# A change to a kernel

A Trainium2 kernel in raw Bass. Each change is traced through the code before it is run; then its result is given, and at the end why.

## The inputs

The reference program's inputs, by name, type and shape:

~~~text
dense_ctx: float32 [2048, 16]
ids: int32 [2048, 32]
tbl_0: float32 [12500, 16]
tbl_1: float32 [1000, 16]
tbl_2: float32 [1250, 16]
tbl_3: float32 [1000, 16]
tbl_4: float32 [1000, 16]
tbl_5: float32 [12500, 16]
tbl_6: float32 [1250, 16]
tbl_7: float32 [125000, 16]
tbl_8: float32 [125000, 16]
tbl_9: float32 [12500, 16]
tbl_10: float32 [12500, 16]
tbl_11: float32 [1000, 16]
tbl_12: float32 [1250, 16]
tbl_13: float32 [125000, 16]
tbl_14: float32 [1250, 16]
tbl_15: float32 [125000, 16]
tbl_16: float32 [1250, 16]
tbl_17: float32 [125000, 16]
tbl_18: float32 [1000, 16]
tbl_19: float32 [1250, 16]
tbl_20: float32 [1250, 16]
tbl_21: float32 [1250, 16]
tbl_22: float32 [1250, 16]
tbl_23: float32 [1000, 16]
tbl_24: float32 [1000, 16]
tbl_25: float32 [1250, 16]
tbl_26: float32 [12500, 16]
tbl_27: float32 [125000, 16]
tbl_28: float32 [12500, 16]
tbl_29: float32 [125000, 16]
tbl_30: float32 [125000, 16]
tbl_31: float32 [125000, 16]
W_top1: float32 [512, 512]
b_top1: float32 [512]
W_top2: float32 [512, 256]
b_top2: float32 [256]
W_top3: float32 [256, 1]
~~~

## The kernel

This version passes the check below.

~~~python
from contextlib import ExitStack
import concourse.bass as bass
from concourse import mybir
P = 128
B, F, D = 2048, 32, 16
N_DENSE, H1, H2 = 16, 512, 256
N_PAIRS = F * (F - 1) // 2
TILES = B // P
CHUNKS = (N_PAIRS + N_DENSE) // P
LAST = N_PAIRS - (CHUNKS - 1) * P
F32 = mybir.dt.float32
BF16 = mybir.dt.bfloat16
F16 = mybir.dt.float16
I32 = mybir.dt.int32
ALU = mybir.AluOpType
ACT = mybir.ActivationFunctionType
AX = mybir.AxisListType
VOCABS = [12500, 1000, 1250, 1000, 1000, 12500, 1250, 125000, 125000, 12500, 12500, 1000, 1250, 125000, 1250, 125000,
          1250, 125000, 1000, 1250, 1250, 1250, 1250, 1000, 1000, 1250, 12500, 125000, 12500, 125000, 125000, 125000]
SMALL = [f for f in range(F) if VOCABS[f] == 1250] + [f for f in range(F) if VOCABS[f] == 1000]
LARGE = [f for f in range(F) if f not in SMALL]
FIELDS = SMALL + LARGE
S = len(SMALL)
TENS = sum(VOCABS[f] == 1250 for f in SMALL)
EIGHTS = S - TENS
ROWS = 125
CANDS = [VOCABS[f] // ROWS for f in SMALL]
CAND_AT = [sum(CANDS[:i]) for i in range(S + 1)]
N_CANDS = CAND_AT[S]
SLOTS = max(CANDS)
FAR = -2.0 ** 126
ROUNDS = [(0, 3), (3, 3), (6, 2), (8, 2), (10, 4), (14, 3)]
PARTS = 3
SUB = 16
EVEN = ROWS // 16 * 16
STRETCHES = [(0, 9), (9, 8)]
TURNED = 4
GROUPS = [7, 5, 3]
GROUP_AT = [S + sum(GROUPS[:g]) for g in range(len(GROUPS) + 1)]
RUN = 5
SHIFTS = (S - 1) // 2
CIRCLES = [(GROUPS[0] - 1) // 2, (GROUPS[1] - 1) // 2, 0]
SMALL_PLACE = SHIFTS
PLACES = [SHIFTS + GROUP_AT[g] + sum(CIRCLES[:g + 1]) for g in range(len(GROUPS))]
N_PLACES = SHIFTS + F + sum(CIRCLES)
PAIR_AT = [0, S * SHIFTS]
for g_, n_ in enumerate(GROUPS):
    PAIR_AT.append(PAIR_AT[-1] + n_ * GROUP_AT[g_])
    PAIR_AT.append(PAIR_AT[-1] + n_ * (n_ - 1) // 2)
TURN_SUMS = 3
SUM_AT = TURN_SUMS * P
N_SUMS = N_PAIRS - SUM_AT
LAST_PIECES = [(1, 0, 3), (1, 3, 2), (2, 0, 1), (2, 1, 1), (2, 2, 1)]
def mlp_input_rows():
    rows = []
    def pair(i, j):
        a, b = sorted((FIELDS[i], FIELDS[j]))
        rows.append(a * (2 * F - a - 1) // 2 + b - a - 1)
    for k in range(SHIFTS, 0, -1):
        for i in range(S):
            pair(i, (i - k) % S)
    for a, n, circle in zip(GROUP_AT, GROUPS, CIRCLES):
        for j in range(a, a + n):
            for i in range(a):
                pair(j, i)
        if circle:
            for k in range(circle, 0, -1):
                for i in range(n):
                    pair(a + i, a + (i - k) % n)
        else:
            for k in range(1, n):
                for i in range(n - k):
                    pair(a + i, a + i + k)
    assert sorted(rows) == list(range(N_PAIRS))
    return rows + list(range(N_PAIRS, N_PAIRS + N_DENSE))
def runs_of(fields):
    runs = []
    for pos, f in enumerate(fields):
        if runs and runs[-1][1] + runs[-1][2] == f:
            runs[-1][2] += 1
        else:
            runs.append([pos, f, 1])
    return runs
def dlrm_tower(nc, dense, ids, small_ids, ids_dram, tables, w1, b1, w2, b2, w3, out):
    with ExitStack() as ctx:
        def sb(name, shape, dt=F32):
            return ctx.enter_context(nc.sbuf_tensor(name, shape, dt))
        def sem(name):
            return ctx.enter_context(nc.semaphore(name))
        emb = sb("emb", [P, TILES, N_PLACES * D])
        idx = sb("idx", [P, TILES, F], I32)
        tab = sb("tab", [ROWS, N_CANDS * D])
        parts = sb("parts", [ROWS, PARTS, N_CANDS * D], BF16)
        ids_flat = sb("ids_flat", [P, S, SUB], I32)
        groups_int = sb("groups_int", [P, S, SUB], I32)
        groups_f16 = sb("groups_f16", [P, S, SUB], F16)
        gids = sb("gids", [P, 2, S * P], F16)
        distance = sb("distance", [ROWS, S * P], BF16)
        onehot = sb("onehot", [ROWS, 2, S, P], BF16)
        row_int = sb("row_int", [P, 1], I32)
        row = sb("row", [P, 1])
        minus_row = sb("minus_row", [P, 1])
        row_ten_int = sb("row_ten_int", [P, 1], I32)
        row_ten = sb("row_ten", [P, 1])
        one = sb("one", [P, 1])
        scrap = sb("scrap", [P, 1])
        cand_int = sb("cand_int", [P, SLOTS], I32)
        field_int = sb("field_int", [P, TENS, SLOTS], I32)
        place_int = sb("place_int", [P, TENS * SLOTS], I32)
        same_field = sb("same_field", [P, TENS * SLOTS])
        same_place = sb("same_place", [P, TENS * SLOTS])
        others = sb("others", [P, TENS * SLOTS], BF16)
        far_ten = sb("far_ten", [P, TENS * D * SLOTS], BF16)
        far_eight = sb("far_eight", [P, EIGHTS * D * CANDS[TENS]], BF16)
        tenth = sb("tenth", [P, TILES, F], I32)
        of_ten = sb("of_ten", [P, TILES, F])
        of_eight = sb("of_eight", [P, TILES, F], I32)
        mask = sb("mask", [P, TILES, S * SLOTS], BF16)
        named_ten = sb("named_ten", [P, B], BF16)
        named_eight = sb("named_eight", [P, B], BF16)
        prod = sb("prod", [P, N_PAIRS * D])
        z_last = sb("z_last", [P, 2, (CHUNKS - TURN_SUMS) * P])
        zT = sb("zT", [P, 2, CHUNKS, P])
        h1T = sb("h1T", [P, H1 // P, P])
        h2T = sb("h2T", [P, H2 // P, P])
        y = sb("y", [1, B])
        w1_sb = sb("w1_sb", [P, CHUNKS, H1])
        w2_sb = sb("w2_sb", [P, H1 // P, H2])
        w3_sb = sb("w3_sb", [P, H2 // P])
        b1_sb = sb("b1_sb", [P, H1 // P])
        b2_sb = sb("b2_sb", [P, H2 // P])
        ident = sb("ident", [P, P])
        ident_bf = sb("ident_bf", [P, P], BF16)
        bank = ctx.enter_context(nc.psum_tensor("bank", [P, 8, 512], F32))
        Z_BANK, E_BANK, H1_BANK, H2_BANK, LOOK_BANK = 0, 2, 3, 5, 6
        Y_COL = 2 * P
        END_H1_BANK, END_H2_BANK = (3, 4, 6, 7), (5, 0)
        CAND_BANK, CAND_COL = 3, 400
        WAKE_BANK, WAKES = 5, 12
        TURN_BANK = [(6, 7), (3, 4), (5, 3), (4, 5)]
        first_ids_loaded = sem("first_ids_loaded")
        ids_loaded = sem("ids_loaded")
        flat_loaded = sem("flat_loaded")
        w_loaded = sem("w_loaded")
        dense_loaded = [sem(f"dense_loaded{i}") for i in range(2)]
        ident_zeroed = sem("ident_zeroed")
        ident_ready = sem("ident_ready")
        ident_bf_ready = sem("ident_bf_ready")
        iotas_made = sem("iotas_made")
        ones_made = sem("ones_made")
        consts_made = sem("consts_made")
        row_steps = sem("row_steps")
        others_steps = sem("others_steps")
        groups_steps = sem("groups_steps")
        groups_stored = sem("groups_stored")
        gids_loaded = [sem(f"gids_loaded{i}") for i in range(2)]
        cand_steps = sem("cand_steps")
        masks_made = sem("masks_made")
        awake = sem("awake")
        mask_turned = sem("mask_turned")
        named_made = sem("named_made")
        tab_loaded = [sem(f"tab_loaded{i}") for i in range(len(ROUNDS))]
        tab_copied = sem("tab_copied")
        first_rest = sem("first_rest")
        second_part = sem("second_part")
        parts_made = sem("parts_made")
        first_onehot = sem("first_onehot")
        distance_made = sem("distance_made")
        onehot_made = sem("onehot_made")
        looked = sem("looked")
        picked = sem("picked")
        wrapped = sem("wrapped")
        landed = [[sem(f"landed{g}_{i}") for i in range(2)] for g in range(len(GROUPS))]
        last_landed = [sem(f"last_landed{i}") for i in range(len(LAST_PIECES))]
        e_copied = sem("e_copied")
        made = sem("made")
        last_made = sem("last_made")
        summed = sem("summed")
        z_summed = sem("z_summed")
        z_copied = sem("z_copied")
        h1_ready = sem("h1_ready")
        h1_done = sem("h1_done")
        h1_end = sem("h1_end")
        h2_ready = sem("h2_ready")
        h2_done = sem("h2_done")
        h2_end = sem("h2_end")
        y_ready = sem("y_ready")
        y_copied = sem("y_copied")
        stored = sem("stored")
        dense_v = dense.rearrange("(t p) m -> p t m", p=P)
        scratch = ids_dram[0:1, :, :].rearrange("k f b -> (k f b)")
        def cols_of(r):
            first, n = ROUNDS[r]
            return slice(CAND_AT[first] * D, CAND_AT[first + n] * D)
        def width_of(r):
            first, n = ROUNDS[r]
            return (CAND_AT[first + n] - CAND_AT[first]) * D
        def emb_at(t, place, n):
            return emb[:, bass.ds(t, 1), place * D:(place + n) * D]
        def strided(a, dims):
            return bass.AP(tensor=a.tensor, offset=a.offset, ap=[a.ap[0]] + dims)
        SMALL_STEP, GROUP0_STEP, CIRCLE0_STEP, GROUP1_STEP, CIRCLE1_STEP, BANK_STEP, LAST_STEP = range(7)
        GROUP_STEPS = [GROUP0_STEP, GROUP1_STEP, BANK_STEP]
        STEPS = 7
        COPIES = 3
        LAST_TILE = TILES - 1
        def steps_done(t, step):
            return STEPS * t + step + 1
        def copies_done(t, copy):
            return COPIES * t + copy + 1
        def chunks_done(t, c):
            return CHUNKS * t + c + 1
        SUMS = 2
        def sums_done(t, k):
            return SUMS * t + k + 1
        def rounds_done(t, r):
            return len(ROUNDS) * t + r + 1
        def stretches_done(t, k):
            return len(STRETCHES) * (t - 1) + k + 1
        block = ctx.enter_context(nc.Block())
        def load_tables(eng, r, skip=0, count=None):
            first, n = ROUNDS[r]
            for i in range(first + skip, first + (count or n)):
                rows = tables[SMALL[i]].rearrange("(p x) d -> p (x d)", x=CANDS[i])
                at = slice(CAND_AT[i] * D, CAND_AT[i + 1] * D)
                eng.dma_start(tab[0:EVEN, at], rows[0:EVEN, :]).then_inc(tab_loaded[r], 16)
                eng.dma_start(tab[EVEN:ROWS, at], rows[EVEN:ROWS, :]).then_inc(tab_loaded[r], 16)
        @block.sync
        def _(sp):
            sp.dma_start(ids_flat[:], small_ids.rearrange("f (p n) -> p f n", n=SUB)).then_inc(flat_loaded, 16)
            load_tables(sp, 0)
            def load_gids(t):
                sp.dma_start(gids[:, t % 2, :], scratch[t * S * P:(t + 1) * S * P].rearrange("(o x) -> o x", o=1)
                             .to_broadcast([P, S * P])).then_inc(gids_loaded[t % 2], 16)
            def load_dense(t):
                sp.dma_start(z_last[:, t % 2, N_SUMS:N_SUMS + N_DENSE], dense_v[:, t, :]
                             ).then_inc(dense_loaded[t % 2], 16)
            sp.wait_ge(groups_steps, 4)
            sp.dma_start(scratch.rearrange("(p x) -> p x", p=P), groups_f16[:].rearrange("p f n -> p (f n)")
                         ).then_inc(groups_stored, 16)
            load_tables(sp, 2)
            load_tables(sp, 4, 0, 2)
            sp.wait_ge(groups_stored, 16)
            load_gids(0)
            load_tables(sp, 4, 2)
            load_tables(sp, 5)
            load_gids(1)
            load_dense(0)
            load_dense(1)
            sp.dma_start(w1_sb[:], w1.rearrange("(c p) n -> p c n", p=P)).then_inc(w_loaded, 16)
            sp.dma_start(w2_sb[:], w2.rearrange("(c p) n -> p c n", p=P)).then_inc(w_loaded, 16)
            sp.dma_start(w3_sb[:], w3).then_inc(w_loaded, 16)
            sp.dma_start(b1_sb[:], b1).then_inc(w_loaded, 16)
            sp.dma_start(b2_sb[:], b2).then_inc(w_loaded, 16)
            sp.wait_ge(first_onehot, 1)
            load_gids(2)
            for t in range(2, TILES):
                if t + 1 < TILES:
                    sp.wait_ge(distance_made, stretches_done(t - 1, len(STRETCHES) - 1))
                    load_gids(t + 1)
                sp.wait_ge(summed, chunks_done(t - 2, CHUNKS - 1))
                load_dense(t)
            out_row = out.rearrange("b o -> o b")
            sp.wait_ge(y_copied, TILES)
            sp.dma_start(out_row[:, 0:LAST_TILE * P], y[:, 0:LAST_TILE * P]).then_inc(stored, 16)
            sp.wait_ge(y_copied, TILES + 1)
            sp.dma_start(out_row[:, LAST_TILE * P:B], y[:, LAST_TILE * P:B]).then_inc(stored, 16)
            sp.wait_ge(stored, 32)
        @block.gpsimd
        def _(pool):
            nc.gpsimd.iota(row_int[:], pattern=[[1, 1]], base=0, channel_multiplier=1).then_inc(iotas_made, 1)
            nc.gpsimd.iota(cand_int[:], pattern=[[1, SLOTS]], base=0, channel_multiplier=0).then_inc(iotas_made, 1)
            nc.gpsimd.iota(field_int[:], pattern=[[1, TENS], [0, SLOTS]], base=0, channel_multiplier=0
                           ).then_inc(iotas_made, 1)
            nc.gpsimd.iota(place_int[:], pattern=[[1, TENS * SLOTS]], base=0, channel_multiplier=0
                           ).then_inc(iotas_made, 1)
            nc.gpsimd.memset(ident[:], 0.0).then_inc(ident_zeroed, 1)
            pool.wait_ge(ident_zeroed, 1)
            nc.gpsimd.affine_select(out=ident[:], in_=ident[:], compare_op=ALU.not_equal, fill=1.0, base=0,
                                    pattern=[[-1, P]], channel_multiplier=1).then_inc(ident_ready, 1)
            pool.wait_ge(first_ids_loaded, 16)
            for t in range(TILES):
                if t == 1:
                    pool.wait_ge(ids_loaded, 16)
                for g, n in enumerate(GROUPS):
                    if t >= 2:
                        pool.wait_ge(made, steps_done(t - 2, GROUP_STEPS[g]))
                    for i in range(n):
                        f = FIELDS[GROUP_AT[g] + i]
                        at = (PLACES[g] + i) * D
                        done = landed[g][t % 2]
                        if t == LAST_TILE:
                            for k, (group, first, count) in enumerate(LAST_PIECES):
                                if group == g and first <= i < first + count:
                                    done = last_landed[k]
                        nc.gpsimd.indirect_dma_start(
                            emb[:, t, at:at + D], None, tables[f],
                            bass.IndirectOffsetOnAxis(ap=idx[:, t, f:f + 1], axis=0)
                        ).then_inc(done, 16)
                        place = GROUP_AT[g] + i - S
                        if t < LAST_TILE and place % RUN == RUN - 1:
                            pool.wait_ge(done, 16 * (t // 2 * n + i + 1))
        @block.vector
        def _(dve):
            nc.vector.memset(one[:], 1.0).then_inc(ones_made, 1)
            nc.vector.memset(y[:, 0:1], 0.0).then_inc(y_copied, 1)
            nc.vector.memset(y[:, 1:2], 0.0).then_inc(h1_done, 2)
            dve.wait_ge(iotas_made, 4)
            nc.vector.tensor_copy(row[:], row_int[:]).then_inc(row_steps, 1)
            nc.vector.tensor_scalar(minus_row[:], row_int[:], -1.0, None, ALU.mult).then_inc(consts_made, 1)
            nc.vector.tensor_copy(bank[:, CAND_BANK, CAND_COL:CAND_COL + SLOTS], cand_int[:]).then_inc(consts_made, 1)
            nc.vector.tensor_scalar(row_ten_int[:], row_int[:], 6554, None, ALU.mult).then_inc(row_steps, 1)
            dve.wait_ge(row_steps, 2)
            nc.vector.tensor_scalar(row_ten_int[:], row_ten_int[:], 16, None, ALU.logical_shift_right
                                    ).then_inc(row_steps, 1)
            dve.wait_ge(row_steps, 3)
            nc.vector.tensor_copy(row_ten[:], row_ten_int[:]).then_inc(row_steps, 1)
            dve.wait_ge(row_steps, 4)
            nc.vector.tensor_scalar(same_field[:], field_int[:].rearrange("p f c -> p (f c)"), row_ten[:], FAR,
                                    ALU.is_equal, ALU.mult).then_inc(others_steps, 1)
            nc.vector.tensor_scalar(same_place[:], place_int[:], row[:], -FAR, ALU.is_equal, ALU.mult
                                    ).then_inc(others_steps, 1)
            dve.wait_ge(others_steps, 2)
            nc.vector.tensor_tensor(others[:], same_field[:], same_place[:], ALU.add).then_inc(others_steps, 1)
            dve.wait_ge(others_steps, 3)
            for far, fields, n in ((far_ten, TENS, SLOTS), (far_eight, EIGHTS, CANDS[TENS])):
                nc.vector.tensor_copy(far[:].rearrange("p (f d c) -> p f d c", d=D, c=n),
                                      strided(others[:], [[SLOTS, fields], [0, D], [1, n]])).then_inc(others_steps, 1)
            dve.wait_ge(ident_ready, 1)
            nc.vector.tensor_copy(ident_bf[:], ident[:]).then_inc(ident_bf_ready, 1)
            dve.wait_ge(flat_loaded, 16)
            nc.vector.tensor_scalar(groups_int[:, 0:TENS, :], ids_flat[:, 0:TENS, :], 6554, None, ALU.mult
                                    ).then_inc(groups_steps, 1)
            nc.vector.tensor_scalar(groups_int[:, TENS:S, :], ids_flat[:, TENS:S, :], 3, None,
                                    ALU.logical_shift_right).then_inc(groups_steps, 1)
            dve.wait_ge(groups_steps, 2)
            nc.vector.tensor_scalar(groups_int[:, 0:TENS, :], groups_int[:, 0:TENS, :], 16, None,
                                    ALU.logical_shift_right).then_inc(groups_steps, 1)
            dve.wait_ge(groups_steps, 3)
            nc.vector.tensor_copy(groups_f16[:], groups_int[:]).then_inc(groups_steps, 1)
            def candidates(first, end, steps):
                tiles = slice(first, end)
                nc.vector.tensor_scalar(tenth[:, tiles, :], idx[:, tiles, :], 6554, None, ALU.mult
                                        ).then_inc(cand_steps, 1)
                nc.vector.tensor_scalar(of_eight[:, tiles, :], idx[:, tiles, :], 7, None, ALU.bitwise_and)
                dve.wait_ge(cand_steps, steps + 1)
                nc.vector.tensor_scalar(tenth[:, tiles, :], tenth[:, tiles, :], 16, None, ALU.logical_shift_right
                                        ).then_inc(cand_steps, 1)
                dve.wait_ge(cand_steps, steps + 2)
                nc.vector.scalar_tensor_tensor(out=of_ten[:, tiles, :], in0=tenth[:, tiles, :], scalar=-10.0,
                                               in1=idx[:, tiles, :], op0=ALU.mult, op1=ALU.add
                                               ).then_inc(cand_steps, 1)
                dve.wait_ge(cand_steps, steps + 3)
                for at0, fields, cand in ((0, SMALL[0:TENS], of_ten), (TENS, SMALL[TENS:S], of_eight)):
                    for pos, f, count in runs_of(fields):
                        at = (at0 + pos) * SLOTS
                        c = cand[:, tiles, f:f + count]
                        number = bank[:, CAND_BANK, CAND_COL:CAND_COL + SLOTS]
                        nc.vector.tensor_tensor(
                            mask[:, tiles, at:at + count * SLOTS].rearrange("p t (f c) -> p t f c", c=SLOTS),
                            strided(c, [c.ap[1], c.ap[2], [0, SLOTS]]),
                            strided(number, [[0, end - first], [0, count], [1, SLOTS]]), ALU.is_equal
                        ).then_inc(masks_made, 1)
            dve.wait_ge(first_ids_loaded, 16)
            dve.wait_ge(ids_loaded, 16)
            dve.wait_ge(consts_made, 2)
            candidates(0, TURNED, 0)
            def rest_after_first(r):
                dve.wait_ge(tab_copied, 2 * r + 2)
                left = bank[0:ROWS, r, 0:width_of(r)]
                nc.vector.tensor_tensor(left, left, parts[:, 0, cols_of(r)], ALU.subtract).then_inc(first_rest, 1)
            def third_part(r):
                dve.wait_ge(second_part, r + 1)
                nc.vector.tensor_tensor(parts[:, 2, cols_of(r)], bank[0:ROWS, r, 0:width_of(r)],
                                        parts[:, 1, cols_of(r)], ALU.subtract).then_inc(parts_made, 1)
            def onehot_of_first():
                dve.wait_ge(gids_loaded[0], 16)
                nc.vector.tensor_scalar(onehot[:, 0, :, :].rearrange("p f (j n) -> p f j n", n=SUB),
                                        gids[0:ROWS, 0, :].rearrange("p (j f n) -> p f j n", f=S, n=SUB),
                                        row[0:ROWS, :], None, ALU.is_equal).then_inc(first_onehot, 1)
            def pick(t, r, look_bank=None):
                dve.wait_ge(looked, rounds_done(t, r))
                first, n = ROUNDS[r]
                from_bank = LOOK_BANK + r % 2 if look_bank is None else look_bank
                nc.vector.tensor_reduce(
                    emb_at(t, SMALL_PLACE + first, n).rearrange("p a x -> p (a x)"),
                    bank[:, from_bank, 0:width_of(r)].rearrange("p (x c) -> p x c", c=CANDS[first]),
                    AX.X, ALU.max).then_inc(picked, 1)
            def small_products(t, after=True):
                dve.wait_ge(e_copied, copies_done(t, 0))
                dve.wait_ge(wrapped, t + 1)
                if after:
                    dve.wait_ge(summed, chunks_done(t - 1, 1))
                nc.vector.tensor_tensor(
                    prod[:, 0:PAIR_AT[1] * D].rearrange("p (k x) -> p k x", k=SHIFTS),
                    strided(bank[:, E_BANK, 0:S * D], [[0, SHIFTS], [1, S * D]]),
                    strided(emb_at(t, 0, SHIFTS + S), [[D, SHIFTS], [1, S * D]]), ALU.mult).then_inc(made, 1)
            def group_with_before(t, g, first, n):
                a = GROUP_AT[g]
                at = PAIR_AT[1 + 2 * g] + first * a
                return nc.vector.tensor_tensor(
                    prod[:, at * D:(at + n * a) * D].rearrange("p (j i d) -> p j i d", j=n, d=D),
                    strided(emb_at(t, PLACES[g] + first, n), [[D, n], [0, a], [1, D]]),
                    strided(bank[:, E_BANK, 0:a * D], [[0, n], [D, a], [1, D]]), ALU.mult)
            def circle(t, g):
                a, n, k = GROUP_AT[g], GROUPS[g], CIRCLES[g]
                at = PAIR_AT[2 + 2 * g]
                return nc.vector.tensor_tensor(
                    prod[:, at * D:(at + k * n) * D].rearrange("p (k x) -> p k x", k=k),
                    strided(bank[:, E_BANK, a * D:(a + n) * D], [[0, k], [1, n * D]]),
                    strided(emb_at(t, PLACES[g] - k, k + n), [[D, k], [1, n * D]]), ALU.mult)
            def last_group_inside(t):
                g = len(GROUPS) - 1
                at = PAIR_AT[2 + 2 * g]
                for k in range(1, GROUPS[g]):
                    n = GROUPS[g] - k
                    last = nc.vector.tensor_tensor(
                        prod[:, at * D:(at + n) * D],
                        strided(emb_at(t, PLACES[g], n), [[1, n * D]]),
                        strided(emb_at(t, PLACES[g] + k, n), [[1, n * D]]), ALU.mult)
                    at += n
                return last
            def sum_pairs(t, place, first, end):
                nc.vector.tensor_reduce(z_last[:, place, first - SUM_AT:end - SUM_AT],
                                        prod[:, first * D:end * D].rearrange("p (a d) -> p a d", d=D),
                                        AX.X, ALU.add).then_inc(z_summed, 1)
            def window(t, place, lands, before=1, look=True, last=False):
                small_products(t, before > 0)
                if before == 0:
                    candidates(TURNED, TILES, 3)
                if look:
                    pick(t + 1, 0)
                    pick(t + 1, 1)
                dve.wait_ge(landed[0][place], lands * 16 * GROUPS[0])
                group_with_before(t, 0, 0, GROUPS[0]).then_inc(made, 1)
                if look:
                    pick(t + 1, 2)
                    pick(t + 1, 3)
                dve.wait_ge(e_copied, copies_done(t, 1))
                if before > 0:
                    dve.wait_ge(summed, chunks_done(t - 1, TURN_SUMS - 1))
                    dve.wait_ge(z_summed, sums_done(t - 1, 1))
                circle(t, 0).then_inc(made, 1)
                if last:
                    return
                dve.wait_ge(landed[1][place], lands * 16 * GROUPS[1])
                group_with_before(t, 1, 0, GROUPS[1]).then_inc(made, 1)
                if look:
                    pick(t + 1, 4)
                    pick(t + 1, 5)
                dve.wait_ge(e_copied, copies_done(t, 2))
                circle(t, 1).then_inc(made, 1)
                dve.wait_ge(made, steps_done(t, CIRCLE1_STEP))
                if before > 1:
                    dve.wait_ge(summed, chunks_done(t - 2, CHUNKS - 1))
                sum_pairs(t, place, SUM_AT, PAIR_AT[5])
                dve.wait_ge(landed[2][place], lands * 16 * GROUPS[2])
                group_with_before(t, 2, 0, GROUPS[2]).then_inc(made, 1)
                last_group_inside(t).then_inc(made, 1)
                dve.wait_ge(made, steps_done(t, LAST_STEP))
                sum_pairs(t, place, PAIR_AT[5], N_PAIRS)
            def last_fields(t, place):
                def piece(k):
                    g, first, n = LAST_PIECES[k]
                    dve.wait_ge(last_landed[k], 16 * n)
                    return group_with_before(t, g, first, n)
                row2 = GROUP_AT[2]
                dve.wait_ge(summed, chunks_done(t - 2, CHUNKS - 1))
                piece(0)
                piece(1).then_inc(made, 1)
                dve.wait_ge(e_copied, copies_done(t, 2))
                circle(t, 1)
                piece(2).then_inc(last_made, 1)
                dve.wait_ge(last_made, 1)
                sum_pairs(t, place, SUM_AT, PAIR_AT[5] + row2)
                piece(3)
                piece(4)
                last_group_inside(t).then_inc(last_made, 1)
                dve.wait_ge(last_made, 2)
                sum_pairs(t, place, PAIR_AT[5] + row2, N_PAIRS)
            rest_after_first(0)
            for r in range(len(ROUNDS)):
                if r + 1 < len(ROUNDS):
                    rest_after_first(r + 1)
                third_part(r)
                if r == 2:
                    onehot_of_first()
                if r > 2:
                    pick(0, r - 3, look_bank=r - 3)
            for r in range(len(ROUNDS) - 3, len(ROUNDS)):
                pick(0, r, look_bank=r)
            window(0, 0, 1, before=0)
            window(1, 1, 1, before=1)
            with dve.Fori(0, (TILES - 4) // 2) as j:
                window(2 * j + 2, 0, j + 2, before=2)
                window(2 * j + 3, 1, j + 2, before=2)
            window(TILES - 2, 0, TILES // 2, before=2)
            window(LAST_TILE, 1, TILES // 2, before=2, look=False, last=True)
            last_fields(LAST_TILE, 1)
            t = LAST_TILE
            dve.wait_ge(w_loaded, 80)
            for k, n in enumerate((1, 3)):
                dve.wait_ge(h1_ready, 4 * t + n + 1)
                nc.vector.tensor_scalar(h1T[:, n, :], bank[:, END_H1_BANK[n], 0:P], b1_sb[:, n:n + 1], 0.0,
                                        ALU.add, ALU.max).then_inc(h1_end, 1)
            dve.wait_ge(h2_ready, t + 2)
            nc.vector.tensor_scalar(h2T[:, 1, :], bank[:, END_H2_BANK[1], 0:P], b2_sb[:, 1:2], 0.0,
                                    ALU.add, ALU.max).then_inc(h2_end, 1)
        @block.tensor
        def _(pe):
            n_masks = len(runs_of(SMALL[0:TENS])) + len(runs_of(SMALL[TENS:S]))
            def wake():
                for k in range(WAKES):
                    mm = nc.tensor.matmul(bank[:, WAKE_BANK, :], ident_bf[:], far_ten[:, 0:512], start=True, stop=True)
                mm.then_inc(awake, 1)
            def turn_masks(k):
                for b, rows, first in ((TURN_BANK[k][0], TENS * SLOTS, 0),
                                       (TURN_BANK[k][1], EIGHTS * SLOTS, TENS * SLOTS)):
                    for i in range(TURNED):
                        mm = nc.tensor.matmul(bank[0:rows, b, i * P:(i + 1) * P],
                                              mask[:, k * TURNED + i, first:first + rows], ident_bf[:],
                                              start=True, stop=True)
                    mm.then_inc(mask_turned, 1)
            def look_up(t, place, r, look_bank=None):
                first, n = ROUNDS[r]
                to_bank = LOOK_BANK + r % 2 if look_bank is None else look_bank
                w = CANDS[first] * D
                named, far, field, rows = ((named_ten, far_ten, first, TENS * SLOTS) if first < TENS else
                                           (named_eight, far_eight, first - TENS, EIGHTS * SLOTS))
                nc.tensor.matmul(bank[:, to_bank, 0:n * w], named[0:rows, bass.ts(t, P)],
                                 far[0:rows, field * w:(field + n) * w], start=True, stop=False)
                for i in range(first, first + n):
                    look = bank[:, to_bank, (i - first) * w:(i - first + 1) * w]
                    for k in range(PARTS):
                        mm = nc.tensor.matmul(look, onehot[:, place, i, :],
                                              parts[:, k, CAND_AT[i] * D:CAND_AT[i + 1] * D],
                                              start=False, stop=(i == first + n - 1 and k == PARTS - 1))
                mm.then_inc(looked, 1)
            def look_up_rounds(t, place, rounds):
                for r in rounds:
                    if r == 0:
                        pe.wait_ge(onehot_made, stretches_done(t, len(STRETCHES) - 1))
                    pe.wait_ge(picked, rounds_done(t, r) - 2)
                    look_up(t, place, r)
            def sum_chunk(t, place, c, step):
                pe.wait_ge(made, steps_done(t, step))
                v = prod[:, c * P * D:(c + 1) * P * D].rearrange("p (a d) -> p d a", d=D)
                for d in range(D):
                    mm = nc.tensor.matmul(bank[:, Z_BANK + place, c * P:(c + 1) * P], v[:, d, :], ident[:],
                                          start=(d == 0), stop=(d == D - 1), is_transpose=True)
                mm.then_inc(summed, 1)
            def turn(place, c):
                at = (c - TURN_SUMS) * P
                nc.tensor.matmul(bank[:, Z_BANK + place, c * P:(c + 1) * P], z_last[:, place, at:at + P], ident[:],
                                 start=True, stop=True, is_transpose=True).then_inc(summed, 1)
            def turn_sums(t, place, loads):
                pe.wait_ge(z_summed, sums_done(t, SUMS - 1))
                pe.wait_ge(dense_loaded[place], loads * 16)
                turn(place, 3)
            def layer1(t, place, n):
                if n == 0:
                    pe.wait_ge(z_copied, t + 1)
                pe.wait_ge(h1_done, 4 * t + n + 1)
                for c in range(CHUNKS):
                    mm = nc.tensor.matmul(bank[:, H1_BANK + n % 2, 0:P], w1_sb[:, c, n * P:(n + 1) * P],
                                          zT[:, place, c, :], start=(c == 0), stop=(c == CHUNKS - 1))
                mm.then_inc(h1_ready, 1)
            def layer2(t):
                pe.wait_ge(y_copied, t + 1)
                pe.wait_ge(h1_done, 4 * t + 4 + 2)
                for m in range(H2 // P):
                    for c in range(H1 // P):
                        mm = nc.tensor.matmul(bank[:, H2_BANK, m * P:(m + 1) * P], w2_sb[:, c, m * P:(m + 1) * P],
                                              h1T[:, c, :], start=(c == 0), stop=(c == H1 // P - 1))
                mm.then_inc(h2_ready, 1)
            def layer3(t):
                pe.wait_ge(h2_done, 2 * t + 2)
                for c in range(H2 // P):
                    mm = nc.tensor.matmul(bank[0:1, H2_BANK, Y_COL:Y_COL + P], w3_sb[:, c:c + 1],
                                          h2T[:, c, :], start=(c == 0), stop=(c == H2 // P - 1))
                mm.then_inc(y_ready, 1)
            def window(t, place, loads, before=2, look=True, ahead=True):
                if before > 0:
                    sum_chunk(t - 1, 1 - place, 2, GROUP1_STEP)
                    turn_sums(t - 1, 1 - place, loads)
                if before > 1:
                    layer2(t - 2)
                if before > 0:
                    layer1(t - 1, 1 - place, 0)
                if before > 1:
                    layer3(t - 2)
                if look:
                    look_up_rounds(t + 1, 1 - place, (2, 3))
                sum_chunk(t, place, 0, SMALL_STEP)
                if before > 0:
                    layer1(t - 1, 1 - place, 1)
                else:
                    pe.wait_ge(masks_made, 2 * n_masks)
                    turn_masks(1)
                if look:
                    look_up_rounds(t + 1, 1 - place, (4, 5))
                if before == 0:
                    pe.wait_ge(named_made, 3)
                    turn_masks(2)
                sum_chunk(t, place, 1, CIRCLE0_STEP)
                if before > 0:
                    layer1(t - 1, 1 - place, 2)
                else:
                    pe.wait_ge(named_made, 6)
                    turn_masks(3)
                if ahead:
                    look_up_rounds(t + 2, place, (0,))
                if before > 0:
                    layer1(t - 1, 1 - place, 3)
                if ahead:
                    look_up_rounds(t + 2, place, (1,))
            pe.wait_ge(masks_made, n_masks)
            pe.wait_ge(ident_bf_ready, 1)
            turn_masks(0)
            pe.wait_ge(others_steps, 5)
            wake()
            pe.wait_ge(first_onehot, 1)
            pe.wait_ge(named_made, 2)
            for r in range(len(ROUNDS)):
                pe.wait_ge(parts_made, r + 1)
                look_up(0, 0, r, look_bank=r)
            look_up_rounds(1, 1, (0, 1))
            pe.wait_ge(ident_ready, 1)
            pe.wait_ge(w_loaded, 80)
            window(0, 0, 0, before=0)
            pe.wait_ge(named_made, 8)
            window(1, 1, 1, before=1)
            with pe.Fori(0, (TILES - 4) // 2) as j:
                window(2 * j + 2, 0, j + 1)
                window(2 * j + 3, 1, j + 2)
            window(TILES - 2, 0, TILES // 2 - 1, ahead=False)
            t = LAST_TILE
            sum_chunk(t - 1, 0, 2, GROUP1_STEP)
            layer2(t - 2)
            layer3(t - 2)
            turn_sums(t - 1, 0, TILES // 2)
            layer1(t - 1, 0, 0)
            layer1(t - 1, 0, 1)
            sum_chunk(t, 1, 0, SMALL_STEP)
            layer1(t - 1, 0, 2)
            layer1(t - 1, 0, 3)
            sum_chunk(t, 1, 1, CIRCLE0_STEP)
            layer2(t - 1)
            pe.wait_ge(picked, rounds_done(t, len(ROUNDS) - 1))
            def add_chunks(chunks):
                for c in chunks:
                    for n in range(H1 // P):
                        mm = nc.tensor.matmul(bank[:, END_H1_BANK[n], 0:P], w1_sb[:, c, n * P:(n + 1) * P],
                                              zT[:, 1, c, :], start=(c == 0), stop=(c == CHUNKS - 1))
                        if c == CHUNKS - 1:
                            mm.then_inc(h1_ready, 1)
            pe.wait_ge(z_copied, t + 1)
            add_chunks((0, 1))
            sum_chunk(t, 1, 2, GROUP1_STEP)
            layer3(t - 1)
            pe.wait_ge(z_copied, t + 2)
            add_chunks((2,))
            pe.wait_ge(z_summed, sums_done(t, 1))
            pe.wait_ge(dense_loaded[1], TILES // 2 * 16)
            turn(1, 3)
            pe.wait_ge(z_copied, t + 3)
            add_chunks((3,))
            pe.wait_ge(y_copied, t + 1)
            for m in range(H2 // P):
                for c in range(H1 // P):
                    if m == 0 and c % 2 == 0:
                        pe.wait_ge(h1_done, 4 * t + 2 + c // 2 + 1)
                    elif m == 0:
                        pe.wait_ge(h1_end, c // 2 + 1)
                    mm = nc.tensor.matmul(bank[:, END_H2_BANK[m], 0:P], w2_sb[:, c, m * P:(m + 1) * P],
                                          h1T[:, c, :], start=(c == 0), stop=(c == H1 // P - 1))
                mm.then_inc(h2_ready, 1)
            for c in range(H2 // P):
                if c == 0:
                    pe.wait_ge(h2_done, 2 * t + 1)
                else:
                    pe.wait_ge(h2_end, 1)
                mm = nc.tensor.matmul(bank[0:1, H2_BANK, Y_COL:Y_COL + P], w3_sb[:, c:c + 1],
                                      h2T[:, c, :], start=(c == 0), stop=(c == H2 // P - 1))
            mm.then_inc(y_ready, 1)
        @block.scalar
        def _(act):
            def second_part_of(r):
                act.wait_ge(first_rest, r + 1)
                nc.scalar.copy(parts[:, 1, cols_of(r)], bank[0:ROWS, r, 0:width_of(r)]).then_inc(second_part, 1)
            def first_part_of(r):
                act.wait_ge(tab_loaded[r], 2 * 16 * ROUNDS[r][1])
                c = CANDS[ROUNDS[r][0]]
                nc.scalar.copy(bank[0:ROWS, r, 0:width_of(r)].rearrange("p (f d c) -> p f d c", d=D, c=c),
                               tab[:, cols_of(r)].rearrange("p (f c d) -> p f d c", d=D, c=c)
                               ).then_inc(tab_copied, 1)
                act.wait_ge(tab_copied, 2 * r + 1)
                nc.scalar.copy(parts[:, 0, cols_of(r)], bank[0:ROWS, r, 0:width_of(r)]).then_inc(tab_copied, 1)
            def copy_named(k):
                for i, (named, rows) in enumerate(((named_ten, TENS * SLOTS), (named_eight, EIGHTS * SLOTS))):
                    act.wait_ge(mask_turned, 2 * k + i + 1)
                    nc.scalar.copy(named[0:rows, k * TURNED * P:(k + 1) * TURNED * P],
                                   bank[0:rows, TURN_BANK[k][i], :]).then_inc(named_made, 1)
            def distances(t, place, k, loads, after=True):
                first, n = STRETCHES[k]
                if k == 0:
                    act.wait_ge(gids_loaded[place], 16 * loads)
                    if after:
                        act.wait_ge(onehot_made, stretches_done(t - 1, len(STRETCHES) - 1))
                nc.scalar.activation(
                    distance[:, first * P:(first + n) * P].rearrange("p (f j n) -> p f j n", f=n, n=SUB),
                    gids[0:ROWS, place, :].rearrange("p (j f n) -> p f j n", f=S, n=SUB)[:, first:first + n, :, :],
                    ACT.Abs, bias=minus_row[0:ROWS, :]).then_inc(distance_made, 1)
            def onehots(t, place, k, after_look=True):
                first, n = STRETCHES[k]
                act.wait_ge(distance_made, stretches_done(t, k))
                if after_look and k == 0:
                    act.wait_ge(looked, rounds_done(t - 2, len(ROUNDS) - 1))
                nc.scalar.activation(onehot[:, place, first:first + n, :].rearrange("p f b -> p (f b)"),
                                     distance[:, first * P:(first + n) * P],
                                     ACT.Relu, bias=one[0:ROWS, :], scale=-1.0).then_inc(onehot_made, 1)
            def wrap(t):
                act.wait_ge(picked, rounds_done(t, len(ROUNDS) - 1))
                nc.scalar.copy(emb_at(t, 0, SHIFTS).rearrange("p a x -> p (a x)"),
                               emb_at(t, SMALL_PLACE + S - SHIFTS, SHIFTS).rearrange("p a x -> p (a x)")
                               ).then_inc(wrapped, 1)
            def copy_small(t, after=True):
                if after:
                    act.wait_ge(made, steps_done(t - 1, BANK_STEP))
                nc.scalar.copy(bank[:, E_BANK, 0:S * D], emb_at(t, SMALL_PLACE, S).rearrange("p a x -> p (a x)")
                               ).then_inc(e_copied, 1)
            def copy_group(t, g, read_step):
                act.wait_ge(made, steps_done(t, read_step))
                a, n, k = GROUP_AT[g], GROUPS[g], CIRCLES[g]
                nc.scalar.copy(bank[:, E_BANK, a * D:(a + n) * D],
                               emb_at(t, PLACES[g], n).rearrange("p a x -> p (a x)"))
                nc.scalar.copy(emb_at(t, PLACES[g] - k, k).rearrange("p a x -> p (a x)"),
                               emb_at(t, PLACES[g] + n - k, k).rearrange("p a x -> p (a x)")).then_inc(e_copied, 1)
            def copy_z(t, place):
                act.wait_ge(summed, chunks_done(t, CHUNKS - 1))
                nc.scalar.copy(zT[:, place, :, :],
                               bank[:, Z_BANK + place, :].rearrange("p (c b) -> p c b", c=CHUNKS)
                               ).then_inc(z_copied, 1)
            def relu1(t, n):
                act.wait_ge(h1_ready, 4 * t + n + 1)
                nc.scalar.activation(h1T[:, n, :], bank[:, H1_BANK + n % 2, 0:P], ACT.Relu,
                                     bias=b1_sb[:, n:n + 1]).then_inc(h1_done, 1)
            def relu2(t, m):
                act.wait_ge(h2_ready, t + 1)
                nc.scalar.activation(h2T[:, m, :], bank[:, H2_BANK, m * P:(m + 1) * P], ACT.Relu,
                                     bias=b2_sb[:, m:m + 1]).then_inc(h2_done, 1)
            def copy_y(t):
                act.wait_ge(y_ready, t + 1)
                act.nop(nofuse=True)
                nc.scalar.copy(y[0:1, bass.ts(t, P)], bank[0:1, H2_BANK, Y_COL:Y_COL + P]).then_inc(y_copied, 1)
            def window(t, place, loads, before=2, look=True, ahead=True):
                if ahead:
                    distances(t + 2, place, 0, loads)
                    distances(t + 2, place, 1, loads)
                if before > 0:
                    copy_z(t - 1, 1 - place)
                if before > 1:
                    relu2(t - 2, 0)
                    relu2(t - 2, 1)
                if before > 0:
                    relu1(t - 1, 0)
                if ahead:
                    onehots(t + 2, place, 0)
                copy_group(t, 0, GROUP0_STEP)
                if before == 0:
                    copy_named(1)
                if ahead:
                    onehots(t + 2, place, 1)
                if before > 0:
                    relu1(t - 1, 1)
                else:
                    copy_named(2)
                copy_group(t, 1, GROUP1_STEP)
                if before == 0:
                    copy_named(3)
                if look:
                    wrap(t + 1)
                if before > 0:
                    relu1(t - 1, 2)
                    relu1(t - 1, 3)
                if before > 1:
                    copy_y(t - 2)
                if look:
                    copy_small(t + 1)
            act.dma_start(idx[:, 0, :], ids[:, 0, :]).then_inc(first_ids_loaded, 16)
            act.dma_start(idx[:, 1:TILES, :], ids[:, 1:TILES, :]).then_inc(ids_loaded, 16)
            act.wait_ge(ones_made, 1)
            nc.scalar.activation(scrap[:], one[:], ACT.Relu)
            load_tables(act, 1)
            load_tables(act, 3)
            for r in range(len(ROUNDS)):
                if r == len(ROUNDS) - 1:
                    act.wait_ge(awake, 1)
                first_part_of(r)
                if r > 0:
                    second_part_of(r - 1)
                if r == 1:
                    copy_named(0)
            second_part_of(len(ROUNDS) - 1)
            act.wait_ge(consts_made, 1)
            distances(1, 1, 0, 1, after=False)
            distances(1, 1, 1, 1, after=False)
            wrap(0)
            copy_small(0, after=False)
            onehots(1, 1, 0, after_look=False)
            onehots(1, 1, 1, after_look=False)
            act.wait_ge(w_loaded, 80)
            window(0, 0, 2, before=0)
            window(1, 1, 2, before=1)
            with act.Fori(0, (TILES - 4) // 2) as j:
                window(2 * j + 2, 0, j + 3)
                window(2 * j + 3, 1, j + 3)
            window(TILES - 2, 0, 0, ahead=False)
            t = LAST_TILE
            relu2(t - 2, 0)
            relu2(t - 2, 1)
            copy_y(t - 2)
            copy_z(t - 1, 0)
            relu1(t - 1, 0)
            relu1(t - 1, 1)
            copy_group(t, 0, GROUP0_STEP)
            relu1(t - 1, 2)
            relu1(t - 1, 3)
            def copy_end(c, n):
                act.wait_ge(summed, chunks_done(t, c + n - 1))
                nc.scalar.copy(zT[:, 1, c:c + n, :],
                               bank[:, Z_BANK + 1, c * P:(c + n) * P].rearrange("p (c b) -> p c b", c=n)
                               ).then_inc(z_copied, 1)
            copy_end(0, 2)
            copy_group(t, 1, GROUP1_STEP)
            relu2(t - 1, 0)
            relu2(t - 1, 1)
            copy_end(2, 1)
            copy_y(t - 1)
            copy_end(3, 1)
            for n in (0, 2):
                act.wait_ge(h1_ready, 4 * t + n + 1)
                nc.scalar.activation(h1T[:, n, :], bank[:, END_H1_BANK[n], 0:P], ACT.Relu,
                                     bias=b1_sb[:, n:n + 1]).then_inc(h1_done, 1)
            act.wait_ge(h2_ready, t + 1)
            nc.scalar.activation(h2T[:, 0, :], bank[:, END_H2_BANK[0], 0:P], ACT.Relu,
                                 bias=b2_sb[:, 0:1]).then_inc(h2_done, 1)
            copy_y(t)
def kernel(**inputs):
    import numpy as np
    import concourse.bacc as bacc
    from concourse.bass_utils import run_bass_kernel_spmd
    nc = bacc.Bacc("TRN2", target_bir_lowering=False, num_devices=1)
    arrays = {}
    def given(name, a):
        a = np.ascontiguousarray(a)
        arrays[name] = a
        return nc.dram_tensor(name, a.shape, mybir.dt.from_np(a.dtype), kind="ExternalInput").ap()
    tables = [given(f"tbl_{f}", inputs[f"tbl_{f}"]) for f in range(F)]
    assert [inputs[f"tbl_{f}"].shape[0] for f in range(F)] == VOCABS
    small_ids = np.asarray(inputs["ids"]).T[SMALL]
    args = dict(small_ids=given("small_ids", small_ids), dense=given("dense", inputs["dense_ctx"]), ids=given("ids", np.asarray(inputs["ids"]).reshape(TILES, P, F).transpose(1, 0, 2)),
                tables=tables)
    args["w1"] = given("w1", np.asarray(inputs["W_top1"])[mlp_input_rows()])
    args["w2"] = given("w2", inputs["W_top2"])
    for short, name in (("b1", "b_top1"), ("b2", "b_top2"), ("w3", "W_top3")):
        args[short] = given(short, np.asarray(inputs[name]).reshape(-1, P).T)
    args["ids_dram"] = nc.dram_tensor("small_ids_f16", (2, len(SMALL), B), F16, kind="Internal").ap()
    out = nc.dram_tensor("y_out", (B, 1), F32, kind="ExternalOutput").ap()
    dlrm_tower(nc, out=out, **args)
    r = run_bass_kernel_spmd(nc, [arrays], core_ids=[0])
    return r.results[0]["y_out"]
~~~

## The check

Each version is built for the chip and then run in the instruction-level simulator with its race detector on. The run must end, and the outputs must be finite and agree with the reference within bounds. A version can fail by a data race, a semaphore race, a deadlock, NaN or inf, wrong values, a read of memory that it has not written, or a refusal by the build. The simulator fills memory that was never written with NaN and refuses most reads of bytes that still belong to an earlier tile. The race detector takes semaphore waits and drains, with what follows from them, as order. Queue order serves between TensorE's matmuls and transposes, except in the row-tile case below; on another engine it does not order a compute instruction's write after an earlier compute instruction's read, whatever the distance. It also counts as data races, when nothing orders them, two engines on one PSUM bank and 32-partition quadrant, reads included; two matmuls from different row tiles of one tiling mode into one bank and quadrant; and two Pool instructions in which different Q7 cores both read or both write the same 16 partitions, the cores being counted from each operand's start partition. A wait on an engine's compute instruction covers its earlier compute instructions. Most reads of SBUF or PSUM bytes last written under another tensor's name are refused, padding included.

## Change 1, to the kernel above

~~~diff
--- before.py
+++ after.py
@@ -21,6 +21,7 @@
 LARGE = [f for f in range(F) if f not in SMALL]
 FIELDS = SMALL + LARGE
 S = len(SMALL)
+L = len(LARGE)
 TENS = sum(VOCABS[f] == 1250 for f in SMALL)
 EIGHTS = S - TENS
 ROWS = 125
@@ -37,7 +38,7 @@
 TURNED = 4
 GROUPS = [7, 5, 3]
 GROUP_AT = [S + sum(GROUPS[:g]) for g in range(len(GROUPS) + 1)]
-RUN = 5
+AHEAD = 2
 SHIFTS = (S - 1) // 2
 CIRCLES = [(GROUPS[0] - 1) // 2, (GROUPS[1] - 1) // 2, 0]
 SMALL_PLACE = SHIFTS
@@ -200,7 +201,6 @@
         def strided(a, dims):
             return bass.AP(tensor=a.tensor, offset=a.offset, ap=[a.ap[0]] + dims)
         SMALL_STEP, GROUP0_STEP, CIRCLE0_STEP, GROUP1_STEP, CIRCLE1_STEP, BANK_STEP, LAST_STEP = range(7)
-        GROUP_STEPS = [GROUP0_STEP, GROUP1_STEP, BANK_STEP]
         STEPS = 7
         COPIES = 3
         LAST_TILE = TILES - 1
@@ -278,28 +278,31 @@
             pool.wait_ge(ident_zeroed, 1)
             nc.gpsimd.affine_select(out=ident[:], in_=ident[:], compare_op=ALU.not_equal, fill=1.0, base=0,
                                     pattern=[[-1, P]], channel_multiplier=1).then_inc(ident_ready, 1)
+            def landing(t, place):
+                g = max(k for k in range(len(GROUPS)) if GROUP_AT[k] <= S + place)
+                i = S + place - GROUP_AT[g]
+                if t == LAST_TILE:
+                    for k, (group, first, count) in enumerate(LAST_PIECES):
+                        if group == g and first <= i < first + count:
+                            return last_landed[k], i - first + 1
+                return landed[g][t % 2], t // 2 * GROUPS[g] + i + 1
+            def wait_for_landing(gather):
+                signal, count = landing(gather // L, gather % L)
+                pool.wait_ge(signal, 16 * count)
             pool.wait_ge(first_ids_loaded, 16)
             for t in range(TILES):
                 if t == 1:
                     pool.wait_ge(ids_loaded, 16)
-                for g, n in enumerate(GROUPS):
-                    if t >= 2:
-                        pool.wait_ge(made, steps_done(t - 2, GROUP_STEPS[g]))
-                    for i in range(n):
-                        f = FIELDS[GROUP_AT[g] + i]
-                        at = (PLACES[g] + i) * D
-                        done = landed[g][t % 2]
-                        if t == LAST_TILE:
-                            for k, (group, first, count) in enumerate(LAST_PIECES):
-                                if group == g and first <= i < first + count:
-                                    done = last_landed[k]
-                        nc.gpsimd.indirect_dma_start(
-                            emb[:, t, at:at + D], None, tables[f],
-                            bass.IndirectOffsetOnAxis(ap=idx[:, t, f:f + 1], axis=0)
-                        ).then_inc(done, 16)
-                        place = GROUP_AT[g] + i - S
-                        if t < LAST_TILE and place % RUN == RUN - 1:
-                            pool.wait_ge(done, 16 * (t // 2 * n + i + 1))
+                for place in range(L):
+                    if t * L + place >= AHEAD:
+                        wait_for_landing(t * L + place - AHEAD)
+                    f = FIELDS[S + place]
+                    g = max(k for k in range(len(GROUPS)) if GROUP_AT[k] <= S + place)
+                    at = (PLACES[g] + S + place - GROUP_AT[g]) * D
+                    nc.gpsimd.indirect_dma_start(
+                        emb[:, t, at:at + D], None, tables[f],
+                        bass.IndirectOffsetOnAxis(ap=idx[:, t, f:f + 1], axis=0)
+                    ).then_inc(landing(t, place)[0], 16)
         @block.vector
         def _(dve):
             nc.vector.memset(one[:], 1.0).then_inc(ones_made, 1)
~~~

### Trace

1. The hunks in order.
- `L = len(LARGE)` is new.
- `RUN = 5` becomes `AHEAD = 2`.
- `GROUP_STEPS` is removed.
- In the Pool block, `landing(t, place)` and `wait_for_landing(gather)` are added.
- The gather loop is rewritten. The `made` wait per group and the wait at every fifth place go. Before each gather there is now a wait for the gather two back.
- Touched: `emb`, `idx`, the semaphores `landed[g][t % 2]`, `last_landed[k]`, and Pool's use of `made`. No PSUM bank is touched.

2. Constants. Value 1250 occurs at fields 2, 6, 12, 14, 16, 19, 20, 21, 22, 25, so TENS = 10. Value 1000 occurs at 1, 3, 4, 11, 18, 23, 24, so EIGHTS = 7. Then S = 17, L = 15, and GROUPS 7 + 5 + 3 = 15 agrees. GROUP_AT is 17, 24, 29, 32. PLACES is 28, 37, 42, and N_PLACES is 45. TILES is 16. `GROUP_STEPS` was read only in the removed loop, and `RUN` likewise, so no name dangles.

3. Does each gather keep its destination and semaphore? Place 0 gives g = 0, i = 0, `at` = 28·D. Place 7 gives 17 + 7 = 24, so g = 1, i = 0, `at` = 37·D. Place 14 gives 31, so g = 2, i = 2, `at` = 44·D, ending at 45·D. All fit in the row of `emb`. `FIELDS[S + place]` equals the former `FIELDS[GROUP_AT[g] + i]`. At t = 15, group 1 with i = 0..2 uses `last_landed[0]`, i = 3, 4 uses `last_landed[1]`, and group 2 uses pieces 2, 3, 4. These match `LAST_PIECES`, and the operands of `indirect_dma_start` are of the same form as before. Addresses are right.

4. The removed `made` wait held tile t's gathers until tile t − 2's products were done. Does that expose an overwrite of `emb`? The allocation is `emb = sb("emb", [P, TILES, N_PLACES * D])`, with one plane per tile, and gathers write `emb[:, t, ...]`. Nobody reads plane t's group columns before the `landed` waits for t. The wrap columns of `copy_group` start at PLACES[g] − k: 25 to 27 and 35 to 36, outside 28..34, 37..41 and 42..44. No memory conflict follows from the removal.

5. `idx` reads: tile 0 follows `pool.wait_ge(first_ids_loaded, 16)`. Tile 1 and on follow `pool.wait_ge(ids_loaded, 16)`, placed at t == 1 ahead of the place loop. Closed.

6. Can the new waits hang? Gather G waits only for gather G − 2, which has already been issued. At t = 0, places 0 and 1 have no wait. Gather 15 (t = 1, place 0) waits on gather 13 (t = 0, place 13): `landed[2][0]` ≥ 32, and two increments of 16 come from places 12 and 13. At t = 15, place 9 waits on place 7: `last_landed[0]` ≥ 16. Each count is reachable, and the last two gathers are awaited by the Vector block. No cycle.

7. Which increments can meet a new wait? Run the first trips. Place 0 issues with `landed[0][0]` += 16. Place 1 issues with the same semaphore += 16. Before place 2, Pool waits `landed[0][0]` ≥ 16 with both gathers 0 and 1 in flight. The Trainium skill's DMA page states that a DMA's 16 engines finish independently, each posting +1. It also states that when two DMAs in flight share one semaphore, a wait for the first's count can pass on the second's early completions. For instance 10 from gather 0 and 6 from gather 1 make 16. So the wait can be met by different sets of increments, and gather 0 need not have landed.

8. Is there some order that makes the two completions sequential? The same page says two DMAs through one queue are not ordered in their writes, and that nothing orders DMAs across the 16 engines. There is no wait between places 0 and 1. So the suspicion stands. It recurs: before place 3, `landed[0][0]` ≥ 32 with gather 2 in flight. A middle trip, t = 6, place 4, waits on place 2: `landed[0][0]` ≥ 16·(21 + 3) = 384 with place 3 in flight on the same semaphore. At t = 15, place 9, `last_landed[0]` ≥ 16 has place 8 in flight on it.

9. Compare the old waits. Place 4 waited 16·(t//2·7 + 5) right after issuing i = 4 of group 0. Place 9 waited for i = 2 of group 1, and place 14 for i = 2 of group 2. In each case the count was the whole total issued on that semaphore, so no later increment could stand in. The old last tile had no Pool wait at all. The change therefore brings in partial counts that were absent.

10. Are the Vector waits also harmed? `dve.wait_ge(landed[0][place], lands * 16 * GROUPS[0])` for tile 0 wants 112. Before place 8, Pool waits for place 6, `landed[0][0]` ≥ 112. The gather in flight then, place 7, is on `landed[1][0]`, so that total is exact. For group 1, place 11's count of 80 is waited before place 13, while place 12 is on another semaphore. For group 2, place 14 is waited before t = 1, place 1. So tile 2's increments come only after tile 0's have all landed, and the Vector waits cannot be met falsely. However, tile 2's increments of `landed[0][0]` are no longer ordered after the Vector engine's wait for 112, which the removed `made` wait had ordered. That is a second place of the same family, though milder, because the threshold is already reached.

11. Does the false pass damage data? Pool uses the wait only as pacing, and the consumers use the full totals of step 10, so values would stay right. The fault is the ambiguous wait itself, which the check names as a failure.

12. Weighing: memory, addresses and progress hold. The unordered increments of gathers 0 and 1 against the wait for 16 before place 2 arise at the first paced gather, on every schedule by structure. The forecast is a semaphore race reported on `landed[0][0]`. The remaining doubt is whether the detector treats same-queue gathers as completing in order.

Verdict before the run: it fails with a semaphore race (chance of passing: 12 in 100).

### Result

The version failed with a semaphore race.

~~~text
SemaphoreRace: Pool (I-170) waits for semaphore $139 landed0_0 >= 16, which can be met by Pool (I-164) (incremented it to 16) and also by Pool (I-167) (incremented it to 32): on hardware the wait may pass after either.
~~~

## Trying a fix

Step 7 found this fault: I-164 and I-167 are likely gathers 0 and 1, and I-170 the wait for `landed0_0` >= 16. Step 8 lists recurrences, `last_landed[0]` included. Neighbouring gathers need separate semaphores, with Vector waiting on each.

~~~diff
--- before.py
+++ after.py
@@ -172,6 +172,6 @@
         picked = sem("picked")
         wrapped = sem("wrapped")
-        landed = [[sem(f"landed{g}_{i}") for i in range(2)] for g in range(len(GROUPS))]
-        last_landed = [sem(f"last_landed{i}") for i in range(len(LAST_PIECES))]
+        landed = [[[sem(f"landed{g}_{i}_{h}") for h in range(AHEAD)] for i in range(2)] for g in range(len(GROUPS))]
+        last_landed = [[sem(f"last_landed{k}_{i}") for i in range(LAST_PIECES[k][2])] for k in range(len(LAST_PIECES))]
         e_copied = sem("e_copied")
         made = sem("made")
@@ -285,6 +285,7 @@
                     for k, (group, first, count) in enumerate(LAST_PIECES):
                         if group == g and first <= i < first + count:
-                            return last_landed[k], i - first + 1
-                return landed[g][t % 2], t // 2 * GROUPS[g] + i + 1
+                            return last_landed[k][i - first], 1
+                h = i % AHEAD
+                return landed[g][t % 2][h], t // 2 * len(range(h, GROUPS[g], AHEAD)) + i // AHEAD + 1
             def wait_for_landing(gather):
                 signal, count = landing(gather // L, gather % L)
@@ -428,4 +429,7 @@
                                         prod[:, first * D:end * D].rearrange("p (a d) -> p a d", d=D),
                                         AX.X, ALU.add).then_inc(z_summed, 1)
+            def wait_for_group(g, place, lands):
+                for h in range(AHEAD):
+                    dve.wait_ge(landed[g][place][h], lands * 16 * len(range(h, GROUPS[g], AHEAD)))
             def window(t, place, lands, before=1, look=True, last=False):
                 small_products(t, before > 0)
@@ -435,5 +439,5 @@
                     pick(t + 1, 0)
                     pick(t + 1, 1)
-                dve.wait_ge(landed[0][place], lands * 16 * GROUPS[0])
+                wait_for_group(0, place, lands)
                 group_with_before(t, 0, 0, GROUPS[0]).then_inc(made, 1)
                 if look:
@@ -447,5 +451,5 @@
                 if last:
                     return
-                dve.wait_ge(landed[1][place], lands * 16 * GROUPS[1])
+                wait_for_group(1, place, lands)
                 group_with_before(t, 1, 0, GROUPS[1]).then_inc(made, 1)
                 if look:
@@ -458,5 +462,5 @@
                     dve.wait_ge(summed, chunks_done(t - 2, CHUNKS - 1))
                 sum_pairs(t, place, SUM_AT, PAIR_AT[5])
-                dve.wait_ge(landed[2][place], lands * 16 * GROUPS[2])
+                wait_for_group(2, place, lands)
                 group_with_before(t, 2, 0, GROUPS[2]).then_inc(made, 1)
                 last_group_inside(t).then_inc(made, 1)
@@ -466,5 +470,6 @@
                 def piece(k):
                     g, first, n = LAST_PIECES[k]
-                    dve.wait_ge(last_landed[k], 16 * n)
+                    for signal in last_landed[k]:
+                        dve.wait_ge(signal, 16)
                     return group_with_before(t, g, first, n)
                 row2 = GROUP_AT[2]
~~~

At each Pool wait for gather G - 2, only G - 1 can also be in flight, now on another semaphore. Later increments follow the wait. Per tile the halves count 4 and 3, 3 and 2, 2 and 1, which Vector awaits; tile t + 2's increments follow the counted ones through Pool's waits. Nine more semaphores should fit. The remaining risk is a fault hidden by the early stop, such as an order formerly given by `made`. Chance of passing: 87 in 100.

The patched version passed the check.

The pass bears out that separate semaphores for neighbouring gathers close the race, and no hidden fault showed; the patched version was not run on a chip. The patch cures the fault and keeps two gathers in flight. It gives up nine semaphores and makes Vector wait on two per group, and in the last tile on one per gather of groups 1 and 2. The `last_landed` split was not tested alone, so the run does not show that piece 0 raced.

## Why change 1 failed

The deciding rule stands in the message and in the Trainium skill's DMA page: two DMAs in flight on one semaphore can fill each other's count, and one queue does not order their completions. The kernel before the change shared these semaphores too, but each Pool wait on them asked for everything issued so far on that semaphore.

On a chip the Pool wait could pass early, but in the failing version it only paces. The Vector waits ask for full totals, so by the code the values would likely hold; not run.

The trace in hindsight. The forecast was right. Step 7 decided it.

Step 9 is false in "The old last tile had no Pool wait at all": at t = 15 the removed `if t >= 2` still ran `pool.wait_ge(made, ...)` once per group, three waits. Only the landing wait was limited to `t < LAST_TILE`.

The result settles step 12's doubt: the detector does not take same-queue gathers as completing in order.

Step 10's "second place of the same family" is no fault. Tile 2's increments need no order after the Vector wait, because Pool's own waits order them after the increments which that wait counts. The patched version leaves them unordered after the Vector wait too, and passes. The counts 384, 112 and 80 hold.

To carry over. When a wait asks for less than everything issued on a semaphore, check whether another DMA increments the same semaphore and is ordered neither after the wait nor after the increments that the wait counts; if so, the count does not say which one landed.
